# A change to a kernel

A Trainium2 kernel in raw Bass. Each change is traced through the code before it is run; then its result is given, and at the end why.

## The kernel

This version passes the check below. Parts that the changes do not touch are left out, as marked.

~~~python
from contextlib import ExitStack
import concourse.bass as bass
from concourse import mybir
F32 = mybir.dt.float32
F32R = mybir.dt.float32r
I32 = mybir.dt.int32
U32 = mybir.dt.uint32
ALU = mybir.AluOpType
ACT = mybir.ActivationFunctionType
AX_X = mybir.AxisListType.X
# ... lines 11 to 30 stand in the diff
    if isinstance(value, int) and value <= 0:
# ... lines 32 to 38 stand in the diff
    NP = T // (2 * L)
    E = gateT.shape[1]
    I = wgT.shape[1] // E
    IC = I // P
    DI = inT.shape[2] // 2
# ... lines 44 to 49 stand in the diff
    S = 2
    W = S * L
    G = 4
    NG = NT // G
    HT = 2
    TP = HT * P
# ... lines 56 to 62 stand in the diff
    with ExitStack() as ctx:
        def sb(name, shape, dt=F32):
            return ctx.enter_context(nc.sbuf_tensor(name, shape, dt))
        def sem(name):
            return ctx.enter_context(nc.semaphore(name))
        X = sb("X", [P, NT, D])
# ... lines 69 to 72 left out
        in_sb = sb("in_sb", [P, 2, 2 * DI])
# ... lines 74 to 77 left out
        ch = sb("ch", [P, 2, C, ALOG + NS])
        negA = sb("negA", [P, 2, C, NS])
        skip_sb = sb("skip_sb", [P, 2, C, P])
        id_sb = sb("id_sb", [P, P])
# ... lines 82 to 90 left out
        sel = sb("sel", [ROWS, BC], F32R)
# ... lines 92 to 97 stand in the diff
        mean = sb("mean", [P, NT])
# ... lines 99 to 110 left out
        R = 4
        CW = C * W
        BUF = R * (3 * CW + W) + 3 * CW
        buf = sb("buf", [P, BUF])
        PARTS = 2 * TP + 2 * TP + 4 * I + 4 * I
        with nc.sbuf_tensor("parts", [P, PARTS], F32R) as parts:
# ... lines 117 to 119 left out
        def carve(at, n):
            return buf[:, at:at + n]
# ... lines 122 to 139 left out
        assert 14256 + TILES * E <= BUF
        y_in = carve(0, 8 * G * D).rearrange("p (b t k d) -> p b t k d", t=G, k=2, d=D)
# ... lines 142 to 172 stand in the diff
        def clear_slots(eng):
            eng.wait_ge(s["pad_done"], 1)
            n = TILES * HT // 4
            for a in range(4):
                eng.dma_start(xs[a * n * P:(a + 1) * n * P, :].rearrange("(t p) d -> p t d", p=P),
                              pad_row[:, :].unsqueeze(1).broadcast_to([P, n, DX])).then_inc(s["zeroed"], DMA)
        @block.sync
        def _(sp):
# ... lines 181 to 184 left out
            for j in range(4):
                t0, t1 = j * NT // 4, (j + 1) * NT // 4
                sp.dma_start(X[:, t0:t1, :], x[t0 * P:t1 * P, :].rearrange("(t p) d -> p t d", p=P)
                             ).then_inc(s[f"loaded_x{j}"], DMA)
            for dst, src in [(wg_sb, wgT), (wu_sb, wuT), (wd_sb[:, :, :], wdT)]:
                sp.dma_start(dst, src).then_inc(s["loaded_w"], DMA)
            sp.wait_ge(s["dtp_zeroed"], 1)
            for dst, src in [(in_sb[:, :, :], inT.rearrange("r p n -> p r n")),
                             (xp_sb[:, :, :, :], xpT.rearrange("r p c n -> p r c n")),
# ... lines 194 to 199 stand in the diff
                wait(sp, s["turned_pe"], m * TILES + i - 3)
                wait(sp, s["ids_done"], m * TILES + i - 3)
                sp.dma_start(xin[:, b, :, :], xs[bass.ds(i * TP, TP), :].rearrange("(h p) d -> p h d", h=HT)
                             ).then_inc(s[f"xin{b}"], DMA)
            def experts(m):
                sp.wait_ge(s["scat0"], (m + 1) * NG // 2 * 2 * G * DMA)
# ... lines 206 to 242 left out
        def _(pool):
# ... lines 244 to 252 left out
            def moe(m):
# ... lines 254 to 260 left out
                    pool.sem_inc(s["scatter_turn"], 1)
# ... lines 262 to 270 left out
                def put_outputs(k, q):
                    pool.wait_ge(s["yo_act"], m * TILES + k * 4 + q + 1)
                    pool.sem_inc(s["out_turn"], 1)
                    for h in range(HT):
# ... lines 275 to 308 stand in the diff
                pool.wait_ge(s["y_pair_in"], (p + 1) * DMA)
                wait(pool, s["pair_added"], 2 * p + k)
# ... lines 311 to 319 stand in the diff
            combine(0, 0)
            combine(0, 1)
            rstd(0)
            size_times_input(0, 0)
            pair(0, True, False)
# ... lines 325 to 331 stand in the diff
            V = nc.vector
# ... lines 333 to 343 left out
            def moe(m):
                def stats(g):
# ... lines 346 to 364 left out
                def normalise(g, rows):
                    for t in range(G):
                        ins = V.tensor_scalar(rows[:, t:t + 1, :], X[:, bass.ds(g * G + t, 1), :],
                                              mean[:, bass.ds(g * G + t, 1)], rs[:, bass.ds(g * G + t, 1)],
                                              ALU.subtract, ALU.mult)
                    return ins
# ... lines 371 to 431 left out
                chain(V.tensor_scalar(te[:, :], tef[:, :], float(E - 1), None, ALU.min), "experts_done", m + 1)
# ... lines 433 to 498 left out
            def combine(g, rows):
                xt = X[:, bass.ds(g * G, G), :]
                for k in range(2):
                    V.tensor_tensor(xt, xt, rows[:, :, k, :], ALU.add).then_inc(
                        s["comb_done" if k else "comb_first"], 1)
# ... lines 504 to 510 stand in the diff
            V.tensor_tensor(dtp_parts[1][:, :, :], dtp_sb[:, :, :], dtp_parts[0][:, :, :].bitcast(F32), ALU.subtract)
            for r in range(2):
                for c in range(C):
                    ins = V.tensor_scalar(skip_sb[:, r, c, :], id_sb[:, :], ch[:, r, c, DSK:DSK + 1], None, ALU.mult)
            ins.then_inc(s["skip_ready"], 1)
# ... lines 516 to 525 stand in the diff
                    ins = V.bn_stats(st[:, t, :], X[:, bass.ds(p * G + t, 1), :])
                ins.then_inc(s["dve_norm"], 1)
                dve.wait_ge(s["dve_norm"], done(DVE_NORM, "stats", p))
                dve.sem_inc(s["aggr_turn"], 1)
# ... lines 530 to 602 stand in the diff
                            step_size(pv, rv)
# ... lines 604 to 615 stand in the diff
            pair(0, True, False)
# ... lines 617 to 622 stand in the diff
            def combine_group(g, b, k):
                dve.wait_ge(s[f"y_in{b}"], (k + 1) * DMA)
# ... lines 625 to 630 left out
        def _(act):
            A = nc.scalar
            def moe(m):
# ... lines 634 to 699 left out
                    four(k)
# ... lines 701 to 737 stand in the diff
                    step(A.activation(tmp[:, c * W:(c + 1) * W], bk[:, :], ACT.Abs,
                                      bias=ch[:, r, c, DTB:DTB + 1]))
            def log1pexp(p, r):
# ... lines 741 to 750 stand in the diff
                    ins = A.activation(dA[:, n % R, c, :, 1:],
# ... lines 752 to 784 stand in the diff
                            split_hi(pv, rv)
                        if n == ACT_AT["parts"]:
# ... lines 787 to 809 stand in the diff
        def _(pe):
            M = nc.tensor
            pe.wait_ge(s["loaded_s"], 7 * DMA)
            pe.wait_ge(s["consts"], 2)
            def moe(m):
                def turn(g, b):
# ... lines 816 to 850 left out
                def product(bk, b, at):
                    for c in range(2):
                        cols = slice(at + c * P, at + (c + 1) * P)
                        for j, (w, xx) in enumerate(((w_hi, x_hi), (w_hi, x_lo), (w_lo, x_hi))):
                            ins = M.matmul(bk[:, c * TP:(c + 1) * TP], w[:, b, cols],
                                           xx[:, b, :], start=(j == 0), stop=(j == 2))
                    return ins
                def gate(i, b, h):
                    H = 2 * (m * TILES + i) + h
                    if h == 0:
                        pe.wait_ge(s["xlo_dve"], m * TILES + i + 1)
                        pe.wait_ge(s["wlo_dve"], m * TILES + i + 1)
                    wait(pe, s["silu_act"], H - 1)
                    product(bank[h], b, h * 2 * P).then_inc(s["gate_pe"], 1)
# ... lines 865 to 891 left out
                four(TILES // 4 - 1)
# ... lines 893 to 929 stand in the diff
                    ins.then_inc(s["pe_pre"], 1)
            def project_out(u, r, after):
                pe.wait_ge(s["gated"], u + 1)
                after()
                for t in range(G):
                    for c in range(C):
# ... lines 936 to 961 stand in the diff
                for r in range(2):
                    u = p * 2 + r
# ... lines 964 to 998 stand in the diff
                pair(p, False, False)
            pair(NP - 1, False, True)
            for n in range(NS - SUM_LAG, NS):
                sum_states(NP - 1, 1, n)
            project_out(2 * NP - 1, 1, lambda: pe.wait_ge(
# ... lines 1004 to 1006 left out
def kernel(**inputs):
# ... lines 1008 to 1012 left out
    T, D = x.shape[0] * x.shape[1], x.shape[2]
    wg, wu, wd = a["ffn_wg"], a["ffn_wu"], a["ffn_wd"]
    E, I, _ = wg.shape
    NT, IC = T // P, I // P
    NS, RK = a["attn_A_log1"].shape[1], a["attn_dtp_w1"].shape[1]
    DI = a["attn_A_log1"].shape[0]
    C = DI // P
    def chunks(v):
        return v.reshape(C, P, -1).transpose(1, 0, 2)
    def both(f):
        return np.ascontiguousarray(np.stack([f(1), f(2)]))
# ... lines 1024 to 1030 left out
    arrays = {
# ... lines 1032 to 1034 left out
        "wuT": wu.transpose(2, 0, 1).reshape(D, E * I),
        "wdT": wd.reshape(E, D, IC, P).transpose(3, 0, 2, 1).reshape(P, E * IC, D),
        "inT": both(lambda r: a[f"attn_in_w{r}"].T),
# ... lines 1038 to 1044 stand in the diff
        "ident": np.eye(P, dtype=np.float32),
        "tri": np.triu(np.ones((P, P), np.float32), 1),
        "e_rank": np.tile(np.arange(E, 0, -1, dtype=np.float32), (P, 1)),
        "e_reset": reset.reshape(P, E * NT),
# ... lines 1049 to 1054 stand in the diff
    for name, v in arrays.items():
        v = np.ascontiguousarray(v)
        launch[name] = v
        args.append(nc.dram_tensor(name, v.shape, mybir.dt.from_np(v.dtype), kind="ExternalInput").ap())
# ... lines 1059 to 1062 left out
~~~

## The check

Each version is built for the chip and then run in the instruction-level simulator with its race detector on. The run must end, and the outputs must be finite and agree with the reference within bounds. A version can fail by a data race, a semaphore race, a deadlock, NaN or inf, wrong values, a read of memory that it has not written, or a refusal by the build. The simulator fills memory that was never written with NaN and refuses most reads of bytes that still belong to an earlier tile. The race detector takes semaphore waits and drains, with what follows from them, as order. Queue order serves between TensorE's matmuls and transposes, except in the row-tile case below; on another engine it does not order a compute instruction's write after an earlier compute instruction's read, whatever the distance. It also counts as data races, when nothing orders them, two engines on one PSUM bank and 32-partition quadrant, reads included; two matmuls from different row tiles of one tiling mode into one bank and quadrant; and two Pool instructions in which different Q7 cores both read or both write the same 16 partitions, the cores being counted from each operand's start partition. A wait on an engine's compute instruction covers its earlier compute instructions. Most reads of SBUF or PSUM bytes last written under another tensor's name are refused, padding included.

## Change 1, to the kernel above

~~~diff
--- before.py
+++ after.py
@@ -11,20 +11,33 @@
 P = 128
 DMA = 16
 EPS = 1e-5
-DVE_PRE = [f"{s}{r}" for r in (0, 1) for s in (
-    "tap1c0_", "tap1c1_", "tap2c0_", "tap2c1_", "tap3c0_", "tap3c1_", "lo", "delta")]
+DVE_PRE = [f"{s}{r}" for r in (0, 1) for s in ("lo", "delta")]
 ACT_PRE = [f"{s}{r}" for r in (0, 1) for s in (
-    "conv0_", "conv1_", "zs0_", "zs1_", "xc", "hi", "relu0_", "abs0_", "relu1_", "abs1_",
-    "exp", "ln")]
+    "xc0_", "xc1_", "z0_", "z1_", "hi", "relu0_", "abs0_", "relu1_", "abs1_", "exp", "ln")]
 PE_PRE = [f"{s}{r}" for r in (0, 1) for s in (
-    "xi0_", "xi1_", "z0_", "z1_", "xdbl", "dt0_", "dt1_")]
-DVE_NORM = ["stats", "aggr", "vareps", "xn"]
-ACT_NORM = ["xnT", "xnTrev"]
-DVE_AT = {"taps": (1, 2, 3), "lo": 8, "size": 12, "res": 12, "stats": 7, "xn": 11}
-POOL_AT = {"first": 3, "second": 5, "gate": 2, "rstd": 8, "du": 12}
-ACT_AT = {"y": 1, "conv": 0, "silus": 6, "hi": 8, "parts": 10, "ln": 11, "xnT": 14}
-PE_AT = {"xi": 0, "z": 5, "xdbl": 7, "dt": 9, "out": 11, "xt": 13}
-DECAY_LEAD, COPY_LEAD, SPREAD_LEAD, SUM_LAG = 2, 1, 2, 2
+    "conv0_", "conv1_", "z0_", "z1_", "xdbl", "dt0_", "dt1_")]
+DVE_NORM = ["stats", "aggr", "shift"]
+ACT_NORM = ["xn", "xnT", "xnTrev"]
+DVE_AT = {"gate": 2, "stats": 4, "lo": 6, "shift": 9, "size": 10, "res": 13}
+POOL_AT = {"first": 0, "second": 1, "rstd": 6, "du": 12}
+ACT_AT = {"silus": 2, "hi": 5, "parts": 8, "ln": 9, "xn": 11, "xnT": 14}
+PE_AT = {"conv0": 0, "conv1": 1, "z": 2, "xdbl": 4, "dt": 7, "out": 11, "xt": 12}
+NSTATE = 16
+POOL_UNITS = (5, 8, 11, 14)
+MUL_LEAD, SPREAD_B, SPREAD_C, SPREAD_P = 3, 2, 3, 5
+COPY_C, COPY_P, DECAY_LEAD, SUM_LAG = 2, 4, 3, 2
+def pool_before(u, n):
+    whole, part = divmod(n, NSTATE)
+    return (u + whole) * len(POOL_UNITS) + sum(m < part for m in POOL_UNITS)
+def on_pool(n):
+    return n % NSTATE in POOL_UNITS
+def vector_before(u, n):
+    whole, part = divmod(n, NSTATE)
+    return (u + whole) * (NSTATE - len(POOL_UNITS)) + sum(m not in POOL_UNITS for m in range(part))
+def rows_of_C(u, n):
+    return u * NSTATE + n + pool_before(u, n + SPREAD_P - SPREAD_C)
+def rows_of_B(u, n):
+    return u * NSTATE + n - (SPREAD_P - SPREAD_C) + 1 + pool_before(u, n)
 def done(steps, name, turn):
     return turn * len(steps) + steps.index(name) + 1
 def wait(eng, sem, value):
@@ -32,7 +45,7 @@
         return
     eng.wait_ge(sem, value)
 def macaron_kernel(nc, x, gateT, wgT, wuT, wdT, inT, xpT, dtpT, chan, outT, ident, tri, e_rank,
-                   e_reset, tile_rank, dest, pad, out):
+                   e_reset, tile_rank, dest, pad, taps, out):
     T, D = x.shape
     L = 256
     NT = T // P
@@ -44,6 +57,7 @@
     C = DI // P
     NS = 16
     RK = dtpT.shape[1]
+    KW = taps.shape[1]
     BC = 2 * NS
     LOW = 2 * BC
     ROWS = LOW + BC + RK
@@ -56,7 +70,7 @@
     TILES = -(-(2 * T + E * (TP - 1)) // TP)
     TILES = -(-TILES // 4) * 4
     assert D == P and C == 2 and I == 512 and W == 512 and NG == NP and NG % 2 == 0
-    CONV, CB, DTB, DSK, ALOG = 0, 4, 5, 6, 7
+    CB, DTB, DSK, ALOG = 0, 1, 2, 3
     DX = D + 2
     xs = nc.dram_tensor("slot_rows", [TILES * TP, DX], F32, kind="Internal").ap()
     yt = nc.dram_tensor("token_outputs", [2 * T + 4 * TP, D], F32, kind="Internal").ap()
@@ -92,6 +106,8 @@
         assert 8 * C * W <= 2 * E * I
         unit = [wgu[:, k * C * W:(k + 1) * C * W] for k in range(8)]
         MV = sb("MV", [P, G, 2])
+        shift = sb("shift", [P, G])
+        xn4 = sb("xn4", [P, G, D])
         st = sb("st", [P, G, 6])
         ve = sb("ve", [P, NT])
         rs = sb("rs", [P, NT])
@@ -142,31 +158,35 @@
         ZEROED = 4 * DMA
         idx = sb("idx", [P, 2, 2 * G], U32)
         dA = over[:, 0:R * CW].rearrange("p (b c s t) -> p b c s t", b=R, c=C, s=S)
-        prod = carve(0, R * CW).rearrange("p (b w) -> p b w", b=R)
-        hs = carve(R * CW, R * CW).rearrange("p (b w) -> p b w", b=R)
-        hC = carve(2 * R * CW, R * CW).rearrange("p (b w) -> p b w", b=R)
-        Cs = carve(3 * R * CW, R * W).rearrange("p (b w) -> p b w", b=R)
-        rest = R * (3 * CW + W)
+        hs = carve(0, R * CW).rearrange("p (b w) -> p b w", b=R)
+        hC = carve(R * CW, R * CW).rearrange("p (b w) -> p b w", b=R)
+        Cs = carve(2 * R * CW, R * W).rearrange("p (b w) -> p b w", b=R)
+        rest = R * (2 * CW + W)
+        prod = carve(rest, 2 * CW).rearrange("p (b w) -> p b w", b=2)
+        Bs = carve(rest + 2 * CW, 2 * W).rearrange("p (b w) -> p b w", b=2)
         tmp = over[:, R * CW:(R + 1) * CW]
-        xnT = carve(rest, 2 * W).rearrange("p (b s t) -> p b s t", b=2, s=S)
-        gat = carve(rest + CW, CW)
-        xn4 = carve(rest + 2 * CW, W).rearrange("p (t d) -> p t d", d=D)
+        xnT = carve(rest + 3 * CW, 2 * W).rearrange("p (b s t) -> p b s t", b=2, s=S)
+        gat = carve(rest + 4 * CW, CW)
+        assert rest + 5 * CW + 2 * KW * DI == BUF and 14256 + TILES * E <= BUF - 2 * KW * DI
+        tapW = carve(BUF - 2 * KW * DI, 2 * KW * DI).rearrange("p (r j d) -> p r j d", r=2, j=KW)
         BCs = [sb(f"BCs{r}", [ROWS, W], F32R) for r in (0, 1)]
         xc = [unit[0], unit[4]]
         zs = [unit[1], unit[5]]
         delta = [unit[2], unit[6]]
         du = [unit[3], unit[7]]
-        bank = [ctx.enter_context(nc.psum_tensor(f"bank{i}", [P, 512], F32)) for i in range(8)]
+        pairs = [ctx.enter_context(nc.psum_tensor(f"bank{2 * i}_{2 * i + 1}", [P, 1024], F32)) for i in range(4)]
+        bank = [pairs[i // 2][:, (i % 2) * 512:(i % 2 + 1) * 512] for i in range(8)]
+        B_bank, row_bank = bank[2], bank[3]
         names = """
-            scatter_turn out_turn aggr_turn loaded_x0 loaded_x1 loaded_x2 loaded_x3 loaded_s loaded_m
+            scatter_turn rstd_turn out_turn aggr_turn loaded_x0 loaded_x1 loaded_x2 loaded_x3 loaded_s loaded_m
             loaded_w zeroed pad_in pad_done y_pair_in y_in0 y_in1 y_in2 y_in3 ids_done consts
             stats_done dve_norm act_norm xt_pre vareps_done rstd_done xn_done xt_done xnT_done
             logit_done logits_act route_dve route_pe route_act stage_done scat0 scat1 xin0 xin1 xin2
             xin3 st0 st1 st2 st3 turned_pe xhi_act xlo_dve whi_act wlo_dve pad_found gate_pe up_pe
             silu_act hid_dve down_pe yo_act comb_done comb_first stored diff_done mask_done slots_done
-            experts_done expA_done pair_added dtp_zeroed skip_ready y_copied gated du_done dve_pre
-            act_pre pe_pre rstd_pre res_done pe_post negA_done bcB_ready bcC_ready dA_ready mul_done
-            scan_done Cs_ready hC_ready y_done""".split()
+            experts_done expA_done pair_added dtp_zeroed taps_ready skip_ready gated du_done dve_pre
+            act_pre pe_pre vareps_pre rstd_pre res_done pe_post negA_done bcB_ready rows_ready rows_copied dA_ready
+            dP_ready0 dP_ready1 mul_done pool_mul_done scan_done0 scan_done1 hC_ready y_done""".split()
         s = {n: sem(n) for n in names}
         block = ctx.enter_context(nc.Block())
         NITER = NG // 2
@@ -194,6 +214,7 @@
                              (dtp_sb[BC:BC + RK, :, :], dtpT.rearrange("r k n -> k r n")),
                              (dtp_sb[LOW + BC:, :, :], dtpT.rearrange("r k n -> k r n")),
                              (ch[:, :, :, :], chan.rearrange("r p c n -> p r c n")),
+                             (tapW, taps.unsqueeze(0).broadcast_to([P, 2, KW, DI])),
                              (out_sb[:, :, :, :], outT.rearrange("r p c n -> p r c n"))]:
                 sp.dma_start(dst, src).then_inc(s["loaded_m"], DMA)
             def load_slots(m, i, b):
@@ -275,34 +296,60 @@
                         pool.indirect_dma_start(
                             out=yt[:, :], out_offset=bass.IndirectOffsetOnAxis(ap=ids[:, q, h:h + 1], axis=0),
                             in_=yo[:, q, h, :], in_offset=None).then_inc(s[f"st{q}"], DMA)
+                if m == 0:
+                    pool.wait_ge(s["loaded_m"], 7 * DMA)
+                    for r in range(2):
+                        pool.tensor_tensor(tapW[:, r, :, :], tapW[:, r, :, :],
+                                           in_sb[:, r, 0:DI].unsqueeze(1).broadcast_to([P, KW, DI]),
+                                           ALU.mult).then_inc(s["taps_ready"], 1)
                 with pool.Fori(0, TILES // 4) as k:
                     for q in range(4):
                         put_outputs(k, q)
             moe(0)
             def rstd(p):
-                pool.wait_ge(s["dve_norm"], done(DVE_NORM, "vareps", p))
+                pool.wait_ge(s["dve_norm"], done(DVE_NORM, "aggr", p))
+                pool.sem_inc(s["rstd_turn"], 1)
+                pool.tensor_scalar(ve[:, 0:G], MV[:, :, 1], EPS, None, ALU.add).then_inc(s["vareps_pre"], 1)
+                pool.wait_ge(s["vareps_pre"], p + 1)
                 pool.tensor_tensor(rs[:, 0:G], ve[:, 0:G], half[:, 0:G], ALU.pow).then_inc(s["rstd_pre"], 1)
+            def product(p, r, n):
+                u = p * 2 + r
+                j = POOL_UNITS.index(n)
+                turn = pool_before(u, n)
+                pool.wait_ge(s["rows_copied"], rows_of_B(u, n) + 1)
+                if j >= 2:
+                    pool.wait_ge(s["scan_done1"], u * NS + POOL_UNITS[j - 2] + 1)
+                else:
+                    wait(pool, s["scan_done1"], (u - 1) * NS + POOL_UNITS[j - 2] + 1)
+                pool.wait_ge(s["du_done"], u + 1)
+                pool.tensor_tensor(prod[:, j % 2, :].rearrange("p (c w) -> p c w", c=C),
+                                   du[r].rearrange("p (c w) -> p c w", c=C),
+                                   Bs[:, j % 2, :].unsqueeze(1).broadcast_to([P, C, W]),
+                                   ALU.mult).then_inc(s["pool_mul_done"], 1)
+            def times_C(p, r, n):
+                u = p * 2 + r
+                N = u * NS + n
+                b = n % R
+                pool.wait_ge(s["scan_done1"], N + 1)
+                pool.wait_ge(s["rows_copied"], rows_of_C(u, n) + 1)
+                wait(pool, s["y_done"], N + 1 - R)
+                pool.tensor_tensor(hC[:, b, :].rearrange("p (c w) -> p c w", c=C),
+                                   hs[:, b, :].rearrange("p (c w) -> p c w", c=C),
+                                   Cs[:, b, :].unsqueeze(1).broadcast_to([P, C, W]),
+                                   ALU.mult).then_inc(s["hC_ready"], 1)
             def pair(p, first, last):
                 for r in range(2):
                     for n in range(NS):
-                        N = p * 2 * NS + r * NS + n
-                        b = n % R
-                        pool.wait_ge(s["scan_done"], N + 1)
-                        pool.wait_ge(s["Cs_ready"], N + 1)
-                        wait(pool, s["y_done"], N + 1 - R)
-                        pool.tensor_tensor(hC[:, b, :].rearrange("p (c w) -> p c w", c=C),
-                                           hs[:, b, :].rearrange("p (c w) -> p c w", c=C),
-                                           Cs[:, b, :].unsqueeze(1).broadcast_to([P, C, W]),
-                                           ALU.mult).then_inc(s["hC_ready"], 1)
+                        times_C(p, r, n)
+                        if n + MUL_LEAD < NS and on_pool(n + MUL_LEAD):
+                            product(p, r, n + MUL_LEAD)
                         if r == 0 and not last:
                             if n == POOL_AT["first"]:
                                 combine(p + 1, 0)
                             if n == POOL_AT["second"]:
                                 combine(p + 1, 1)
-                        if n == POOL_AT["gate"] and not (first and r == 0):
-                            gate(p * 2 + r - 1, 1 - r)
-                        if n == POOL_AT["rstd"] and r == 0 and not last:
-                            rstd(p + 1)
+                            if n == POOL_AT["rstd"]:
+                                rstd(p + 1)
                         if n == POOL_AT["du"] and not (last and r == 1):
                             size_times_input(p + r, 1 - r)
             def combine(p, k):
@@ -311,9 +358,6 @@
                 pool.sem_inc(s["out_turn"], 1)
                 xt = X[:, bass.ds(p * G, G), :]
                 pool.tensor_tensor(xt, xt, y_pair[:, :, k, :], ALU.add).then_inc(s["pair_added"], 1)
-            def gate(u, r):
-                pool.wait_ge(s["y_copied"], u + 1)
-                pool.tensor_tensor(gat, gat, zs[r], ALU.mult).then_inc(s["gated"], 1)
             def size_times_input(p, r):
                 pool.wait_ge(s["dve_pre"], done(DVE_PRE, f"delta{r}", p))
                 pool.tensor_tensor(du[r], delta[r], xc[r], ALU.mult).then_inc(s["du_done"], 1)
@@ -325,7 +369,6 @@
             with pool.Fori(1, NP - 1) as p:
                 pair(p, False, False)
             pair(NP - 1, False, True)
-            gate(2 * NP - 1, 1)
             moe(1)
         @block.vector
         def _(dve):
@@ -504,7 +547,7 @@
                     if k == 0:
                         dve.wait_ge(s["comb_first"], g + 1)
             moe(0)
-            dve.wait_ge(s["loaded_m"], 6 * DMA)
+            dve.wait_ge(s["loaded_m"], 7 * DMA)
             dve.wait_ge(s["expA_done"], 1)
             V.tensor_scalar(negA[:, :, :, :], negA[:, :, :, :], -1.0, None, ALU.mult).then_inc(s["negA_done"], 1)
             chain(V.tensor_copy(dtp_parts[0][:, :, :], dtp_sb[:, :, :]))
@@ -516,10 +559,8 @@
             for b in range(4):
                 dve.wait_ge(s[f"st{b}"], TILES // 4 * HT * DMA)
             chain(V.memset(dA[:, :, :, :, 0:1], 0.0))
-            def step_done(name, turn):
-                dve.wait_ge(s["dve_pre"], done(DVE_PRE, name, turn))
             def layernorm(p):
-                wait(dve, s["dve_norm"], done(DVE_NORM, "xn", p - 1))
+                wait(dve, s["act_norm"], done(ACT_NORM, "xn", p - 1))
                 dve.wait_ge(s["pair_added"], 2 * p + 2)
                 dve.sem_inc(s["aggr_turn"], 1)
                 for t in range(G):
@@ -530,73 +571,80 @@
                 for t in range(G):
                     ins = V.bn_aggr(MV[:, t, :], st[:, t, :])
                 ins.then_inc(s["dve_norm"], 1)
+            def mean_shift(p):
+                dve.wait_ge(s["rstd_pre"], p + 1)
                 dve.wait_ge(s["dve_norm"], done(DVE_NORM, "aggr", p))
-                V.tensor_scalar(ve[:, 0:G], MV[:, :, 1], EPS, None, ALU.add).then_inc(s["dve_norm"], 1)
-            def normalise(p):
-                dve.wait_ge(s["rstd_pre"], p + 1)
-                wait(dve, s["xt_pre"], p)
-                for t in range(G):
-                    ins = V.tensor_scalar(xn4[:, t, :], X[:, bass.ds(p * G + t, 1), :], MV[:, t, 0:1],
-                                          rs[:, t:t + 1], ALU.subtract, ALU.mult)
-                ins.then_inc(s["dve_norm"], 1)
-            def taps(p, r, j):
-                for c in range(C):
-                    acc = tmp.rearrange("p (c s t) -> p c s t", c=C, s=S)[:, c, :, j:]
-                    xi = bank[6 + c][:, :].rearrange("p (s t) -> p s t", s=S)[:, :, 0:L - j]
-                    if j == 1:
-                        dve.wait_ge(s["act_pre"], done(ACT_PRE, f"conv1_{r}", p))
-                    else:
-                        step_done(f"tap{j - 1}c{c}_{r}", p)
-                    V.scalar_tensor_tensor(out=acc, in0=xi, scalar=ch[:, r, c, 3 - j:4 - j], in1=acc,
-                                           op0=ALU.mult, op1=ALU.add).then_inc(s["dve_pre"], 1)
+                V.scalar_tensor_tensor(out=shift[:, :], in0=MV[:, :, 0], scalar=-1.0, in1=rs[:, 0:G],
+                                       op0=ALU.mult, op1=ALU.mult).then_inc(s["dve_norm"], 1)
             def split_lo(p, r):
                 dve.wait_ge(s["act_pre"], done(ACT_PRE, f"hi{r}", p))
                 V.tensor_tensor(BCs[r][LOW:ROWS, :], bank[6][LOW:ROWS, :], BCs[r][LOW:ROWS, :].bitcast(F32),
                                 ALU.subtract).then_inc(s["dve_pre"], 1)
             def step_size(p, r):
                 dve.wait_ge(s["act_pre"], done(ACT_PRE, f"ln{r}", p))
-                V.tensor_tensor(delta[r], delta[r], tmp, ALU.add).then_inc(s["dve_pre"], 1)
+                V.tensor_tensor(delta[r], delta[r], pairs[3][:, :], ALU.add).then_inc(s["dve_pre"], 1)
             def post_residual(u, p, r):
                 dve.wait_ge(s["pe_post"], u + 1)
                 xp4 = X[:, bass.ds(p * G, G), :]
                 V.tensor_tensor(xp4, xp4, bank[6][:, :].rearrange("p (t d) -> p t d", t=G),
                                 ALU.add).then_inc(s["res_done"], 1)
+            def gate(u, r):
+                dve.wait_ge(s["y_done"], (u + 1) * NS)
+                wait(dve, s["pe_post"], u)
+                for c in range(C):
+                    ins = V.tensor_tensor(gat[:, c * W:(c + 1) * W], bank[4 + c], zs[r][:, c * W:(c + 1) * W], ALU.mult)
+                ins.then_inc(s["gated"], 1)
             def product(p, r, n):
-                N = p * 2 * NS + r * NS + n
+                u = p * 2 + r
+                N = u * NS + n
                 if n == 0:
-                    dve.wait_ge(s["du_done"], p * 2 + r + 1)
-                dve.wait_ge(s["bcB_ready"], N + 1)
-                wait(dve, s["scan_done"], N + 1 - R)
-                V.tensor_tensor(prod[:, n % R, :].rearrange("p (c w) -> p c w", c=C),
-                                du[r].rearrange("p (c w) -> p c w", c=C),
-                                bank[n % 2][:, :].unsqueeze(1).broadcast_to([P, C, W]),
-                                ALU.mult).then_inc(s["mul_done"], 1)
+                    dve.wait_ge(s["du_done"], u + 1)
+                dve.wait_ge(s["bcB_ready"], vector_before(u, n) + 1)
+                for c in range(C):
+                    wait(dve, s[f"scan_done{c}"], N)
+                    V.tensor_tensor(bank[c], du[r][:, c * W:(c + 1) * W], B_bank, ALU.mult).then_inc(s["mul_done"], 1)
             def scan(p, r, n):
-                N = p * 2 * NS + r * NS + n
+                u = p * 2 + r
+                N = u * NS + n
                 b = n % R
-                dve.wait_ge(s["dA_ready"], N + 1)
                 wait(dve, s["hC_ready"], N + 1 - R)
-                dve.wait_ge(s["mul_done"], N + 1)
-                V.tensor_tensor_scan(hs[:, b, :], dA[:, b, :, :, :].rearrange("p c s t -> p (c s t)"),
-                                     prod[:, b, :], 0.0, ALU.mult, ALU.add).then_inc(s["scan_done"], 1)
+                if on_pool(n):
+                    turn = pool_before(u, n)
+                    dve.wait_ge(s["pool_mul_done"], turn + 1)
+                    for c in range(C):
+                        dve.wait_ge(s[f"dP_ready{c}"], turn + 1)
+                        for q in range(S):
+                            w = slice(c * W + q * L, c * W + (q + 1) * L)
+                            ins = V.tensor_tensor_scan(hs[:, b, w], bank[c][:, q * L:(q + 1) * L],
+                                                       prod[:, POOL_UNITS.index(n) % 2, w], 0.0, ALU.mult, ALU.add)
+                        ins.then_inc(s[f"scan_done{c}"], 1)
+                else:
+                    turn = vector_before(u, n)
+                    dve.wait_ge(s["dA_ready"], turn + 1)
+                    for c in range(C):
+                        w = slice(c * W, (c + 1) * W)
+                        dve.wait_ge(s["mul_done"], 2 * turn + c + 1)
+                        V.tensor_tensor_scan(hs[:, b, w], dA[:, b, c, :, :].rearrange("p s t -> p (s t)"),
+                                             bank[c], 0.0, ALU.mult, ALU.add).then_inc(s[f"scan_done{c}"], 1)
             def pair(p, first, last):
                 for r in range(2):
                     u = p * 2 + r
                     pv, rv = (p, 1) if r == 0 else (p + 1, 0)
                     prep = not (last and r == 1)
                     for n in range(NS):
-                        if n < NS - 1:
+                        scan(p, r, n)
+                        if n == NS - 1:
+                            if prep:
+                                product(pv, rv, 0)
+                        elif not on_pool(n + 1):
                             product(p, r, n + 1)
-                        elif prep:
-                            product(pv, rv, 0)
-                        scan(p, r, n)
                         if not (first and r == 0):
+                            if n == DVE_AT["gate"]:
+                                gate(u - 1, 1 - r)
                             if n == DVE_AT["res"]:
                                 post_residual(u - 1, p - 1 if r == 0 else p, 1 - r)
                         if not prep:
                             continue
-                        if n in DVE_AT["taps"]:
-                            taps(pv, rv, n - DVE_AT["taps"][0] + 1)
                         if n == DVE_AT["lo"]:
                             split_lo(pv, rv)
                         if n == DVE_AT["size"]:
@@ -604,12 +652,10 @@
                         if r == 0 and not last:
                             if n == DVE_AT["stats"]:
                                 layernorm(p + 1)
-                            if n == DVE_AT["xn"]:
-                                normalise(p + 1)
+                            if n == DVE_AT["shift"]:
+                                mean_shift(p + 1)
             layernorm(0)
-            normalise(0)
-            for j in (1, 2, 3):
-                taps(0, 0, j)
+            mean_shift(0)
             split_lo(0, 0)
             step_size(0, 0)
             product(0, 0, 0)
@@ -617,6 +663,7 @@
             with dve.Fori(1, NP - 1) as p:
                 pair(p, False, False)
             pair(NP - 1, False, True)
+            gate(2 * NP - 1, 1)
             dve.wait_ge(s["hC_ready"], 2 * NP * NS)
             dve.wait_ge(s["res_done"], 2 * NP - 1)
             moe(1)
@@ -701,37 +748,39 @@
                 four(TILES // 4 - 1)
                 copy_out(TILES - 1, 3, TILES // 4 - 1)
             moe(0)
-            act.wait_ge(s["loaded_m"], 6 * DMA)
+            act.wait_ge(s["loaded_m"], 7 * DMA)
             A.activation(negA[:, :, :, :], ch[:, :, :, ALOG:ALOG + NS], ACT.Exp).then_inc(s["expA_done"], 1)
             act.wait_ge(s["negA_done"], 1)
             def step(ins):
                 ins.then_inc(s["act_pre"], 1)
+            def normalise(p):
+                act.wait_ge(s["dve_norm"], done(DVE_NORM, "shift", p))
+                wait(act, s["xt_pre"], p)
+                for t in range(G):
+                    ins = A.activation(xn4[:, t, :], X[:, bass.ds(p * G + t, 1), :].rearrange("p t d -> p (t d)"),
+                                       ACT.Identity, bias=shift[:, t:t + 1], scale=rs[:, t:t + 1])
+                ins.then_inc(s["act_norm"], 1)
             def normT(p):
                 act.wait_ge(s["xt_pre"], p + 1)
                 wait(act, s["pe_pre"], done(PE_PRE, "z1_1", p - 1))
-                src = bank[7][:, :].rearrange("p (s t) -> p s t", s=S)
+                src = bank[7].rearrange("p (s t) -> p s t", s=S)
                 A.activation(xnT[:, 0, :, :], src, ACT.Copy).then_inc(s["act_norm"], 1)
                 A.activation(xnT[:, 1, :, ::-1], src, ACT.Copy).then_inc(s["act_norm"], 1)
-            def conv_start(p, r):
-                wait(act, s["dve_pre"], done(DVE_PRE, "delta0", p) if r else done(DVE_PRE, "delta1", p - 1))
+            def silus(p, r):
                 for c in range(C):
-                    act.wait_ge(s["pe_pre"], done(PE_PRE, f"xi{c}_{r}", p))
-                    step(A.activation(tmp[:, c * W:(c + 1) * W], bank[6 + c][:, :], ACT.Identity,
-                                      bias=ch[:, r, c, CB:CB + 1], scale=ch[:, r, c, 3:4]))
-            def silus(p, r):
+                    act.wait_ge(s["pe_pre"], done(PE_PRE, f"conv{c}_{r}", p))
+                    step(A.activation(xc[r][:, c * W:(c + 1) * W], bank[6 + c], ACT.Silu, bias=ch[:, r, c, CB:CB + 1]))
                 if not isinstance(p, int) or 2 * p + r >= 2:
                     act.wait_ge(s["gated"], 2 * p + r - 1)
                 for c in range(C):
                     act.wait_ge(s["pe_pre"], done(PE_PRE, f"z{c}_{r}", p))
-                    step(A.activation(zs[r][:, c * W:(c + 1) * W], bank[6 + c][:, :], ACT.Silu))
-                act.wait_ge(s["dve_pre"], done(DVE_PRE, f"tap3c1_{r}", p))
-                step(A.activation(xc[r], tmp, ACT.Silu))
+                    step(A.activation(zs[r][:, c * W:(c + 1) * W], bank[6 + c], ACT.Silu))
                 A.preload_act_table_set("natural_log_exp_and_others")
             def split_hi(p, r):
                 act.wait_ge(s["pe_pre"], done(PE_PRE, f"xdbl{r}", p))
                 step(A.activation(BCs[r][:, :], bank[6][0:ROWS, :], ACT.Copy))
             def softplus_parts(p, r):
-                for c, bk in ((0, bank[7]), (1, bank[6])):
+                for c, bk in ((0, bank[6]), (1, bank[7])):
                     act.wait_ge(s["pe_pre"], done(PE_PRE, f"dt{c}_{r}", p))
                     step(A.activation(delta[r][:, c * W:(c + 1) * W], bk[:, :], ACT.Relu,
                                       bias=ch[:, r, c, DTB:DTB + 1]))
@@ -741,10 +790,10 @@
                 act.wait_ge(s["act_pre"], done(ACT_PRE, f"abs1_{r}", p))
                 step(A.activation(tmp, tmp, ACT.Exp, scale=-1.0))
                 act.wait_ge(s["act_pre"], done(ACT_PRE, f"exp{r}", p))
-                step(A.activation(tmp, tmp, ACT.Ln, bias=1.0))
+                step(A.activation(pairs[3][:, :], tmp, ACT.Ln, bias=1.0))
             def decay(p, r, n):
-                N = p * 2 * NS + r * NS + n
-                wait(act, s["scan_done"], N + 1 - R)
+                u = p * 2 + r
+                wait(act, s["scan_done1"], u * NS + n + 1 - R)
                 if n == 0:
                     act.wait_ge(s["dve_pre"], done(DVE_PRE, f"delta{r}", p))
                 for c in range(C):
@@ -752,33 +801,41 @@
                                        delta[r][:, c * W:(c + 1) * W].rearrange("p (s t) -> p s t", s=S)[:, :, 1:],
                                        ACT.Exp, scale=negA[:, r, c, n:n + 1])
                 ins.then_inc(s["dA_ready"], 1)
+            def decay_to_bank(p, r, n):
+                for c in range(C):
+                    act.wait_ge(s[f"scan_done{c}"], p * 2 * NS + r * NS + n)
+                    A.activation(bank[c], delta[r][:, c * W:(c + 1) * W], ACT.Exp,
+                                 scale=negA[:, r, c, n:n + 1]).then_inc(s[f"dP_ready{c}"], 1)
             def copy_C(p, r, n):
-                N = p * 2 * NS + r * NS + n
-                act.wait_ge(s["bcC_ready"], N + 1)
-                wait(act, s["hC_ready"], N + 1 - R)
-                A.activation(Cs[:, n % R, :], bank[2 + n % 2][:, :], ACT.Copy).then_inc(s["Cs_ready"], 1)
-            def copy_y(u):
-                act.wait_ge(s["y_done"], (u + 1) * NS)
-                wait(act, s["pe_post"], u)
-                for c in range(C):
-                    ins = A.activation(gat[:, c * W:(c + 1) * W], bank[4 + c][:, :], ACT.Copy)
-                ins.then_inc(s["y_copied"], 1)
+                u = p * 2 + r
+                act.wait_ge(s["rows_ready"], rows_of_C(u, n) + 1)
+                wait(act, s["hC_ready"], u * NS + n + 1 - R)
+                A.activation(Cs[:, n % R, :], row_bank, ACT.Copy).then_inc(s["rows_copied"], 1)
+            def copy_B(p, r, n):
+                u = p * 2 + r
+                act.wait_ge(s["rows_ready"], rows_of_B(u, n) + 1)
+                wait(act, s["pool_mul_done"], pool_before(u, n) - 1)
+                A.activation(Bs[:, POOL_UNITS.index(n) % 2, :], row_bank, ACT.Copy).then_inc(s["rows_copied"], 1)
             def pair(p, first, last):
                 for r in range(2):
                     pv, rv = (p, 1) if r == 0 else (p + 1, 0)
                     prep = not (last and r == 1)
                     for n in range(NS):
-                        for f, lead in ((decay, DECAY_LEAD), (copy_C, COPY_LEAD)):
-                            if n + lead < NS:
-                                f(p, r, n + lead)
-                            elif prep:
-                                f(pv, rv, n + lead - NS)
-                        if n == ACT_AT["y"] and not (first and r == 0):
-                            copy_y(p * 2 + r - 1)
+                        if n + COPY_C < NS:
+                            copy_C(p, r, n + COPY_C)
+                        elif prep:
+                            copy_C(pv, rv, n + COPY_C - NS)
+                        if n + COPY_P < NS and on_pool(n + COPY_P):
+                            copy_B(p, r, n + COPY_P)
+                        if n + DECAY_LEAD < NS:
+                            if not on_pool(n + DECAY_LEAD):
+                                decay(p, r, n + DECAY_LEAD)
+                        elif prep:
+                            decay(pv, rv, n + DECAY_LEAD - NS)
+                        if n + 1 < NS and on_pool(n + 1):
+                            decay_to_bank(p, r, n + 1)
                         if not prep:
                             continue
-                        if n == ACT_AT["conv"]:
-                            conv_start(pv, rv)
                         if n == ACT_AT["silus"]:
                             silus(pv, rv)
                         if n == ACT_AT["hi"]:
@@ -787,23 +844,25 @@
                             softplus_parts(pv, rv)
                         if n == ACT_AT["ln"]:
                             log1pexp(pv, rv)
-                        if n == ACT_AT["xnT"] and r == 0 and not last:
-                            normT(p + 1)
+                        if r == 0 and not last:
+                            if n == ACT_AT["xn"]:
+                                normalise(p + 1)
+                            if n == ACT_AT["xnT"]:
+                                normT(p + 1)
+            normalise(0)
             normT(0)
-            conv_start(0, 0)
             silus(0, 0)
             split_hi(0, 0)
             softplus_parts(0, 0)
             log1pexp(0, 0)
             for n in range(DECAY_LEAD):
                 decay(0, 0, n)
-            for n in range(COPY_LEAD):
+            for n in range(COPY_C):
                 copy_C(0, 0, n)
             pair(0, True, False)
             with act.Fori(1, NP - 1) as p:
                 pair(p, False, False)
             pair(NP - 1, False, True)
-            copy_y(2 * NP - 1)
             act.wait_ge(s["res_done"], 2 * NP)
             moe(1)
         @block.tensor
@@ -893,37 +952,43 @@
                 down(TILES - 1, 1, 3)
             moe(0)
             pe.wait_ge(s["yo_act"], TILES)
-            pe.wait_ge(s["loaded_m"], 6 * DMA)
+            pe.wait_ge(s["loaded_m"], 7 * DMA)
             def turn_norm(p):
-                pe.wait_ge(s["dve_norm"], done(DVE_NORM, "xn", p))
+                pe.wait_ge(s["act_norm"], done(ACT_NORM, "xn", p))
                 if not (isinstance(p, int) and p == 0):
-                    pe.wait_ge(s["act_pre"], done(ACT_PRE, "abs0_1", p - 1))
+                    pe.wait_ge(s["dve_pre"], done(DVE_PRE, "delta1", p - 1))
                 for t in range(G):
                     ins = M.transpose(bank[7][:, t * P:(t + 1) * P], xn4[:, t, :], id_sb[:, :])
                 ins.then_inc(s["xt_pre"], 1)
-            def project_in(p, r, part):
-                if part == 0:
-                    pe.wait_ge(s["act_norm"], done(ACT_NORM, "xnTrev", p))
-                    if r == 1:
-                        pe.wait_ge(s["act_pre"], done(ACT_PRE, "abs1_0", p))
-                    if not isinstance(p, int) or 2 * p + r >= 3:
-                        pe.wait_ge(s["res_done"], 2 * p + r - 2)
-                else:
-                    pe.wait_ge(s["dve_pre"], done(DVE_PRE, f"tap3c1_{r}", p))
+            def convolve(p, r, c):
+                pe.wait_ge(s["act_norm"], done(ACT_NORM, "xnTrev", p))
+                if c == 0 and (not isinstance(p, int) or 2 * p + r >= 2):
+                    pe.wait_ge(s["res_done"], 2 * p + r - 1)
+                if r == 1:
+                    pe.wait_ge(s["dve_pre"], done(DVE_PRE, "delta0", p))
+                elif not (isinstance(p, int) and p == 0):
+                    pe.wait_ge(s["dve_pre"], done(DVE_PRE, "delta1", p - 1))
+                acc = bank[6 + c].rearrange("p (s t) -> p s t", s=S)
+                for j in range(KW):
+                    ins = M.matmul(acc[:, :, j:], tapW[:, r, j, c * P:(c + 1) * P], xnT[:, r, :, 0:L - j],
+                                   start=(j == 0), stop=(j == KW - 1), skip_group_check=True)
+                ins.then_inc(s["pe_pre"], 1)
+            def project_z(p, r):
                 for c in range(C):
-                    at = part * DI + c * P
-                    M.matmul(bank[6 + c][:, :], in_sb[:, r, at:at + P],
+                    pe.wait_ge(s["act_pre"], done(ACT_PRE, f"xc{c}_{r}", p))
+                    M.matmul(bank[6 + c], in_sb[:, r, DI + c * P:DI + (c + 1) * P],
                              xnT[:, r, :, :].rearrange("p s t -> p (s t)"),
                              start=True, stop=True).then_inc(s["pe_pre"], 1)
             def project_x(p, r):
-                pe.wait_ge(s["act_pre"], done(ACT_PRE, f"xc{r}", p))
+                pe.wait_ge(s["act_pre"], done(ACT_PRE, f"z0_{r}", p))
                 for c in range(C):
                     ins = M.matmul(bank[6][0:ROWS, :], xp_sb[:, r, c, :], xc[r][:, c * W:(c + 1) * W],
                                    start=(c == 0), stop=(c == C - 1))
                 ins.then_inc(s["pe_pre"], 1)
             def project_dt(p, r):
                 pe.wait_ge(s["dve_pre"], done(DVE_PRE, f"lo{r}", p))
-                for c, bk in ((0, bank[7]), (1, bank[6])):
+                pe.wait_ge(s["act_pre"], done(ACT_PRE, f"z1_{r}", p))
+                for c, bk in ((0, bank[6]), (1, bank[7])):
                     for k in range(2):
                         ins = M.matmul(bk[:, :], dtp_parts[k][:, r, c * P:(c + 1) * P], BCs[r][:, :],
                                        start=(k == 0), stop=(k == 1))
@@ -936,26 +1001,31 @@
                         ins = M.matmul(bank[6][:, t * D:(t + 1) * D], gat[:, c * W + t * P:c * W + (t + 1) * P],
                                        out_sb[:, r, c, :], start=(c == 0), stop=(c == C - 1))
                 ins.then_inc(s["pe_post"], 1)
-            def spread(p, r, n):
-                N = p * 2 * NS + r * NS + n
+            def row(r, k, to):
+                return M.matmul(to, sel[:, k:k + 1].broadcast_to([ROWS, P]), BCs[r][:, :], start=True, stop=True)
+            def spread_B(p, r, n):
                 if n == 0:
                     pe.wait_ge(s["dve_pre"], done(DVE_PRE, f"lo{r}", p))
-                wait(pe, s["mul_done"], N - 1)
-                M.matmul(bank[n % 2][:, :], sel[:, n:n + 1].broadcast_to([ROWS, P]), BCs[r][:, :],
-                         start=True, stop=True).then_inc(s["bcB_ready"], 1)
-                wait(pe, s["Cs_ready"], N - 1)
-                M.matmul(bank[2 + n % 2][:, :], sel[:, NS + n:NS + n + 1].broadcast_to([ROWS, P]), BCs[r][:, :],
-                         start=True, stop=True).then_inc(s["bcC_ready"], 1)
+                wait(pe, s["mul_done"], 2 * vector_before(p * 2 + r, n))
+                row(r, n, B_bank).then_inc(s["bcB_ready"], 1)
+            def spread_C(p, r, n):
+                if n == 0:
+                    pe.wait_ge(s["dve_pre"], done(DVE_PRE, f"lo{r}", p))
+                wait(pe, s["rows_copied"], rows_of_C(p * 2 + r, n))
+                row(r, NS + n, row_bank).then_inc(s["rows_ready"], 1)
+            def spread_pool_B(p, r, n):
+                pe.wait_ge(s["rows_copied"], rows_of_B(p * 2 + r, n))
+                row(r, n, row_bank).then_inc(s["rows_ready"], 1)
             def sum_states(p, r, n):
                 N = p * 2 * NS + r * NS + n
                 if n == 0:
-                    wait(pe, s["y_copied"], p * 2 + r)
+                    wait(pe, s["gated"], p * 2 + r)
                     for c in range(C):
-                        M.matmul(bank[4 + c][:, :], skip_sb[:, r, c, :], xc[r][:, c * W:(c + 1) * W],
+                        M.matmul(bank[4 + c], skip_sb[:, r, c, :], xc[r][:, c * W:(c + 1) * W],
                                  start=True, stop=False, skip_group_check=True)
                 pe.wait_ge(s["hC_ready"], N + 1)
                 for c in range(C):
-                    ins = M.matmul(bank[4 + c][:, :], id_sb[:, :], hC[:, n % R, c * W:(c + 1) * W],
+                    ins = M.matmul(bank[4 + c], id_sb[:, :], hC[:, n % R, c * W:(c + 1) * W],
                                    start=False, stop=(n == NS - 1), skip_group_check=True)
                 ins.then_inc(s["y_done"], 1)
             def pair(p, first, last):
@@ -964,35 +1034,48 @@
                     pv, rv = (p, 1) if r == 0 else (p + 1, 0)
                     prep = not (last and r == 1)
                     for n in range(NS):
-                        if n + SPREAD_LEAD < NS:
-                            spread(p, r, n + SPREAD_LEAD)
+                        if n + SPREAD_B < NS:
+                            if not on_pool(n + SPREAD_B):
+                                spread_B(p, r, n + SPREAD_B)
                         elif prep:
-                            spread(pv, rv, n + SPREAD_LEAD - NS)
+                            spread_B(pv, rv, n + SPREAD_B - NS)
+                        if n + SPREAD_C < NS:
+                            spread_C(p, r, n + SPREAD_C)
+                        elif prep:
+                            spread_C(pv, rv, n + SPREAD_C - NS)
+                        if n + SPREAD_P < NS and on_pool(n + SPREAD_P):
+                            spread_pool_B(p, r, n + SPREAD_P)
                         if prep:
-                            if n == PE_AT["xi"]:
-                                project_in(pv, rv, 0)
+                            if n == PE_AT["conv0"]:
+                                convolve(pv, rv, 0)
+                            if n == PE_AT["conv1"]:
+                                convolve(pv, rv, 1)
                             if n == PE_AT["z"]:
-                                project_in(pv, rv, 1)
+                                project_z(pv, rv)
                             if n == PE_AT["xdbl"]:
                                 project_x(pv, rv)
                             if n == PE_AT["dt"]:
                                 project_dt(pv, rv)
                         if n == PE_AT["out"] and not (first and r == 0):
                             project_out(u - 1, 1 - r, lambda: wait(
-                                pe, s["act_pre"], done(ACT_PRE, f"abs1_{rv}", pv) if prep else 0))
+                                pe, s["dve_pre"], done(DVE_PRE, f"delta{rv}", pv) if prep else 0))
                         if n == PE_AT["xt"] and r == 0 and not last:
                             turn_norm(p + 1)
                         if n >= SUM_LAG:
                             sum_states(p, r, n - SUM_LAG)
                         elif not (first and r == 0):
                             sum_states(p if r else p - 1, 1 - r, n - SUM_LAG + NS)
+            pe.wait_ge(s["taps_ready"], 2)
             turn_norm(0)
-            project_in(0, 0, 0)
-            project_in(0, 0, 1)
+            convolve(0, 0, 0)
+            convolve(0, 0, 1)
+            project_z(0, 0)
             project_x(0, 0)
             project_dt(0, 0)
-            for n in range(SPREAD_LEAD):
-                spread(0, 0, n)
+            for n in range(SPREAD_C):
+                if n < SPREAD_B:
+                    spread_B(0, 0, n)
+                spread_C(0, 0, n)
             pe.wait_ge(s["skip_ready"], 1)
             pair(0, True, False)
             with pe.Fori(1, NP - 1) as p:
@@ -1038,7 +1121,7 @@
         "xpT": both(lambda r: chunks(rows_twice(a[f"attn_xp_w{r}"]).T)),
         "dtpT": both(lambda r: a[f"attn_dtp_w{r}"].T),
         "chan": both(lambda r: chunks(np.concatenate(
-            [a[f"attn_conv_w{r}"].reshape(DI, -1), a[f"attn_conv_b{r}"].reshape(DI, 1),
+            [a[f"attn_conv_b{r}"].reshape(DI, 1),
              a[f"attn_dtp_b{r}"].reshape(DI, 1), a[f"attn_Dvec{r}"].reshape(DI, 1),
              a[f"attn_A_log{r}"]], 1))),
         "outT": both(lambda r: chunks(a[f"attn_out_w{r}"].T)),
@@ -1049,6 +1132,7 @@
         "tile_rank": np.arange(tiles, dtype=np.float32).reshape(1, tiles),
         "dest": np.ascontiguousarray(np.arange(2 * T, dtype=np.float32).reshape(NT, P, 2).transpose(1, 0, 2)),
         "pad": (2 * T + np.arange(P, dtype=np.float32)).reshape(P, 1),
+        "taps": both(lambda r: a[f"attn_conv_w{r}"].reshape(DI, -1)[:, ::-1].T),
     }
     nc = bacc.Bacc("TRN2", target_bir_lowering=False, num_devices=1)
     launch, args = {}, []
~~~

### Trace

1. Hunks in order.
- Step tables: `DVE_PRE` 2 names per r, `ACT_PRE` 11, `PE_PRE` 7, `ACT_NORM` gains `xn`; new leads and `POOL_UNITS = (5, 8, 11, 14)`.
- Signature: `taps`, `KW`; `CB, DTB, DSK, ALOG = 0, 1, 2, 3`.
- SBUF: `shift`, `xn4` become tensors; `buf` is recarved with `tapW`, `Bs`, 2-slot `prod`.
- PSUM: four 1024-column `pairs`; `B_bank` 2, `row_bank` 3; new semaphores.
- SP: a seventh `loaded_m` DMA.
- Pool: scales `tapW`, makes `ve`, takes four products per unit, loses `gate`.
- Vector: loses `taps` and `normalise`; products go to banks 0 and 1; scans per c; `gate`.
- Scalar: `normalise`, `decay_to_bank`, `copy_B`; loses `conv_start`, `copy_y`.
- TensorE: `convolve`, `project_z`, split spreads, changed waits.
- Host: `chan` loses the conv weights, `taps` added.

2. Carving. CW = 1024, W = 512, so BUF = 4*(3072+512)+3072 = 17408. `rest` = 4*(2048+512) = 10240. `prod` ends at 12288, `Bs` at 13312, `xnT` occupies 13312..14336, `gat` 14336..15360, `tapW` 15360..17408 with KW = 4, DI = 256. The first half of the assert holds exactly. The second keeps moe buffers below 15360; T and E are not printed, but the assert guards it. Net SBUF growth is about 2 KiB; the total cannot be formed.

3. `chan` and `taps`. The order conv_b, dtp_b, Dvec, A_log matches 0, 1, 2, 3. `[:, ::-1].T` gives tap j = conv weight 3-j, laid out [KW, DI], so output at t takes input t-j, as `acc[:, :, j:]` with `xnT[..., 0:L - j]` needs. j = 0 starts over the whole bank and the others add on a subset. The bias moves to the Silu. These values agree with the old form.

4. `loaded_m`. in, xp, dtp twice, ch, tapW, out: 7 DMAs, and all waits say 7. Pool scales `tapW` after that wait, and TensorE waits `taps_ready` 2 before its first convolution. Closed.

5. Norm chain. Does Pool overwrite `ve` or `rs`, or Vector `MV`, too soon? `layernorm(p+1)` waits `act_norm` for `xn` of p, which follows `shift` of p, which follows `rstd_pre` p+1. Pool's next `ve` write waits for the aggr that comes after. The Pool read of `ve` waits `vareps_pre`. Closed.

6. Row bank order. TensorE at step n issues C(n+3), then B(n+5) if that is a Pool unit. Around m = 5: C(3), B(5), C(4). `rows_of_B(0,5)` = 5-3+1+0 = 3 rather than 4? C rows issued before B(5), at step 0, are 0..3, which is four; `SPREAD_P - SPREAD_C` is 5-3 = 2, so the value is 5-2+1 = 4. Corrected: it agrees. `rows_of_C(0,4)` = 4 + pool_before(0,6) = 5, also right. Scalar at step n copies C(n+2), then B(n+4): at step 1, C(3) then B(5), then C(4) at step 2. The orders match.

7. Banks 0 and 1. Product n+1 waits `scan_done{c}` for N, and `decay_to_bank(n + 1)` waits for the same scans. A Vector product and a Scalar decay never belong to the same unit, and the next product follows the scan that waited `dP_ready{c}`. Each Vector instruction has one PSUM tensor input, within the limit that the Trainium skill's PSUM page gives. `spread_B` waits `2 * vector_before`, both halves of the previous product. Closed.

8. Pool products. With j < 2, `POOL_UNITS[j - 2]` is 11 or 14 of the previous unit, the last user of that slot. For u = 0 it is negative and skipped. `du` is rewritten at n = 12 after `scan_done1` of later scans. Closed.

9. Banks 6 and 7 within the prep of unit 1, done during unit 0. `convolve(0,1,0)` waits `delta0` of p = 0, so `pairs[3]` has been read. `project_z` waits `xc{c}_`, `project_x` waits `z0_`, `project_dt` waits `lo` and `z1_`; `log1pexp` writes `pairs[3]` after both Abs reads. In order. `turn_norm(1)` at n = 12 waits `delta1` of p = 0, which Vector posts at n = 10 of the same unit. Closed.

10. Bank 6 against the output projection. `convolve` has
`if c == 0 and (not isinstance(p, int) or 2 * p + r >= 2): pe.wait_ge(s["res_done"], 2 * p + r - 1)`.
The old line was `>= 3` and `2 * p + r - 2`. Which count can exist when it is reached? In `pair(0, True, False)`, r = 0 is unit 0: `project_out` is skipped by `not (first and r == 0)`. Then r = 1, u = 1: `pv, rv` = (1, 0), `prep` true. At n = 0, `PE_AT["conv0"]` = 0 calls `convolve(1, 0, 0)`. 2*1+0 = 2 >= 2, so TensorE waits `res_done` >= 1.

11. Who raises `res_done`? Only `post_residual`, on Vector, after `dve.wait_ge(s["pe_post"], u + 1)`. Its first call is `post_residual(0, ...)` in unit 1 at n = 13, needing `pe_post` >= 1. `pe_post` comes only from `project_out`, whose first call is `project_out(0, ...)` in unit 1 at n = 11, eleven steps later on the same TensorE stream. TensorE waits for a result of its own later instruction.

12. Could a wait on another path release it? The semaphore starts at 0, no moe(0) line shown touches `res_done`, and the instruction stream cannot pass the wait. The old form for unit v = 2 had no wait, and v = 3 needed 1, which unit 1 supplies. Generally, at the start of unit u only u-1 residuals exist, while this asks for v-1 = u. So it also fails in every middle trip.

13. The stall spreads. With no `spread_B` past n = 2 of unit 1, Vector stops at its next `bcB_ready` wait, Scalar at `rows_ready`, Pool at `scan_done1`. Vector's `gate` at n = 2 needs `y_done` 16, and the last two sums of unit 0 sit at TensorE steps 0 and 1, behind the blocked wait, so Vector stops there already.

14. Weighing. Everything in unit 0 and its preamble closes on printed waits, apart from the SBUF total. The circular wait at `convolve(1, 0, 0)` is certain on every schedule, for any NP >= 2. No possible race found is met before it. The forecast is a run that never ends.

Verdict before the run: it deadlocks (chance of passing: 3 in 100).

### Result

The version deadlocked.

~~~text
DeadlockException: Deadlock detected!
simulate(): machine quiescent with 6 timeline(s) still parked — deadlock:
  Core 0: DVE waits for PE, PE waits for DVE.
  The program has branches, so an instruction said to be still to come may never run.
  Core 0: DVE is stuck at I-3431 (EventSemaphore, just before kernel.py:605): bcB_ready (Sem180) is 15 and must be >= 16. PE I-9904 (Matmult, kernel.py:1005) would add 1, but comes 7 instructions after I-9895, where PE is stuck; 56 more instructions would add to it.
  Core 0: PE is stuck at I-9895 (EventSemaphore, just before kernel.py:973): res_done (Sem177) is 0 and must be >= 1. DVE I-3550 (TensorTensor, kernel.py:589) would add 1, but comes 67 instructions after I-3431, where DVE is stuck; 5 more instructions would add to it.
  Core 0: PL is stuck at I-560 (TensorTensor, kernel.py:336): y_done (Sem191) is 14 and must be >= 15. PE I-9902 (Matmult, kernel.py:1028) would add 1, but comes 6 instructions after I-9895, where PE is stuck; 81 more instructions would add to it.
  Core 0: SP is stuck at I-11712 (FusedRegOps, just before kernel.py:246): pair_added (Sem166) is 4 and must be >= 6. PL I-665 (TensorTensor, kernel.py:360) would add 1, but comes 46 instructions after I-560, where PL is stuck; 1 more instruction would add to it.
  Core 0: ACT is stuck at I-7380 (EventSemaphore, just before kernel.py:813): rows_ready (Sem181) is 25 and must be >= 26. PE I-9906 (Matmult, kernel.py:1005) would add 1, but comes 8 instructions after I-9895, where PE is stuck; 94 more instructions would add to it.
~~~

## Trying a fix

Steps 10 and 11 found it: PE parks at `convolve(1, 0, 0)` with `res_done` 0, needing 1, while DVE's first residual needs PE's later `project_out(0, ...)`. DVE, itself parked at `bcB_ready` 15 of 16, is the other half. The wait should count `2 * p + r - 2`.

~~~diff
--- before.py
+++ after.py
@@ -963,6 +963,6 @@
             def convolve(p, r, c):
                 pe.wait_ge(s["act_norm"], done(ACT_NORM, "xnTrev", p))
-                if c == 0 and (not isinstance(p, int) or 2 * p + r >= 2):
-                    pe.wait_ge(s["res_done"], 2 * p + r - 1)
+                if c == 0 and (not isinstance(p, int) or 2 * p + r >= 3):
+                    pe.wait_ge(s["res_done"], 2 * p + r - 2)
                 if r == 1:
                     pe.wait_ge(s["dve_pre"], done(DVE_PRE, "delta0", p))
~~~

Preparing unit v at the start of unit v-1, bank 6 last held the projection of unit v-3, whose residual is number v-2 and is issued at step 13 of unit v-2. The wait is thus reachable and still protects the bank. The `gated` wait in `silus` and the row counts across units agree. The risk left is a race in later pairs or in `moe(1)`, whose lines are partly left out. Chance of passing: 86 in 100.

The patched version passed the check.

The run confirms that the count `2 * p + r - 2` can be met, and the simulator reported no second fault; the patched version was not run on a chip. The patch cures the fault: it keeps the order that bank 6 needs and adds none. It takes back one condition and one count, and the rest of the change stays. The code shows no other place to mend. The remark on `gated` holds: in unit v - 1, `silus` needs v - 1 gates, and `gate` supplies that one at n = 2.

## Why change 1 failed

The rule comes from the code: a wait cannot be met by an increment that depends on later instructions of the waiting stream.

Before the change, the guard `>= 3` with the count `2 * p + r - 2` kept to it. When unit v is prepared, v - 2 residuals have been issued, and the last of them is Vector's last read of bank 6 before the bank is written again. A chip would hang too (not run), and the Trainium skill's page on debugging hangs names unsatisfiable semaphore waits as a cause.

The trace in hindsight. Steps 10 and 11 decided it, with the right cause. Step 13 is false in two places. "so Vector stops there already", meaning at `gate`: in step n = 2 the code runs `scan`, then `product(p, r, n + 1)`, then `gate`, so Vector stops earlier, at `bcB_ready` with 15 against 12 + 3 + 1 = 16. "Pool at `scan_done1`": Pool is stuck on `y_done`, 14 against N + 1 - R = 18 + 1 - 4 = 15. Its Scalar claim holds: `rows_ready` is 25 against 26. The SBUF total that step 2 left open was no obstacle, since the failing version was already built and simulated. The patched version shows no fault in the places closed in steps 3 to 9.

To carry over. When a change to a software pipeline raises a wait's count or lets an earlier unit reach the wait, work out for each unit that reaches it, the first one included, where on the waiting engine's own stream the producer of that count is enabled. If that point lies after the wait, the wait can never be met.
